# A change to a kernel

A Trainium2 kernel in raw Bass. Each change is traced through the code before it is run; then its result is given, and at the end why.

## The inputs

From the reference program:

~~~python
kernel_name = 'mk_seq_preln_d4_jaxref_r8_b746d8'
~~~

The reference program's inputs, by name, type and shape:

~~~text
L0_attn_x: float32 [8, 512, 128]
L0_attn_ln_gamma: float32 [128]
L0_attn_ln_beta: float32 [128]
L0_attn_w_qkv: float32 [128, 384]
L0_attn_b_qkv: float32 [384]
L0_attn_w_out: float32 [128, 128]
L0_attn_b_out: float32 [128]
L0_ffn_Wg: float32 [16, 128]
L0_ffn_bias_corr: float32 [16]
L0_ffn_W1: float32 [16, 64, 128]
L0_ffn_W2: float32 [16, 128, 64]
L0_ffn_Ws1: float32 [128, 128]
L0_ffn_Ws2: float32 [128, 128]
L1_attn_Wq: float32 [128, 128]
L1_attn_bq: float32 [128]
L1_attn_Wk: float32 [128, 128]
L1_attn_bk: float32 [128]
L1_attn_Wv: float32 [128, 128]
L1_attn_bv: float32 [128]
L1_attn_Wp: float32 [128, 128]
L1_attn_bp: float32 [128]
L1_ffn_Wqkv: float32 [384, 128]
L1_ffn_bqkv: float32 [384]
L1_ffn_Wo: float32 [128, 128]
L1_ffn_bo: float32 [128]
L1_ffn_g1: float32 [128]
L1_ffn_be1: float32 [128]
L1_ffn_g2: float32 [128]
L1_ffn_be2: float32 [128]
L1_ffn_Wg: float32 [8, 128]
L1_ffn_W1: float32 [8, 128, 512]
L1_ffn_b1: float32 [8, 512]
L1_ffn_W2: float32 [8, 512, 128]
L1_ffn_b2: float32 [8, 128]
L2_attn_W_in: float32 [128, 512]
L2_attn_conv_w: float32 [256, 4]
L2_attn_conv_b: float32 [256]
L2_attn_W_x: float32 [256, 33]
L2_attn_w_dt: float32 [256]
L2_attn_b_dt: float32 [256]
L2_attn_A_log: float32 [256, 16]
L2_attn_D: float32 [256]
L2_attn_W_out: float32 [256, 128]
L2_ffn_gate_w: float32 [8, 128]
L2_ffn_expert_bias: float32 [8]
L2_ffn_w_up: float32 [8, 512, 128]
L2_ffn_w_down: float32 [8, 128, 512]
L3_attn_Wq: float32 [128, 128]
L3_attn_bq: float32 [128]
L3_attn_Wk: float32 [128, 128]
L3_attn_bk: float32 [128]
L3_attn_Wv: float32 [128, 128]
L3_attn_bv: float32 [128]
L3_attn_Wo: float32 [128, 128]
L3_ffn_Wr: float32 [8, 128]
L3_ffn_A: float32 [8, 64, 128]
L3_ffn_Bw: float32 [8, 128, 64]
~~~

## The kernel

This version passes the check below. Parts that the changes do not touch are left out, as marked.

~~~python
from contextlib import ExitStack
import concourse.bass as bass
import numpy as np
from concourse import mybir
F32 = mybir.dt.float32
BF16, I32 = mybir.dt.bfloat16, mybir.dt.int32
ALU = mybir.AluOpType
ACT = mybir.ActivationFunctionType
AX = mybir.AxisListType
P = 128
B, T, C = 8, 512, 128
NT = T // P
H, HD = 16, 8
# ... lines 14 to 19 left out
EPS = 1e-5
OFFSET_B, OFFSET_C = 22.0, 40.0
DEPTH = 28
LEAD_IN = 110
HALF = P // 2
# ... lines 25 to 30 stand in the diff
DI, DS, DC = 256, 16, 4
NCH = DI // P
REG = B * T + P
# ... lines 34 to 36 left out
ROW = C + 1
# ... lines 38 to 44 left out
PACK_C = [("win", 512), ("convw", 8), ("convb", 2), ("convr", 1024), ("wxd", 256), ("wxp", 192),
          ("wdt", 2), ("bdt", 2), ("alog", 32), ("dcol", 2), ("wout", 256), ("g2", 128), ("be2", 128)]
# ... lines 47 to 49 left out
PACK_KB = [("identb", 128), ("block", 512), ("prefix", 128), ("ones", 128), ("sel32", 32), ("sel16", 1024),
# ... lines 51 to 56 left out
        self.tensor, self.at, o = tensor, {}, 0
# ... lines 58 to 63 left out
class Chain:
    def __init__(self, sem):
        self.sem, self.n = sem, 0
    def __call__(self, eng, instruction):
        self.n += 1
        instruction.then_inc(self.sem, 1)
        eng.wait_ge(self.sem, self.n)
# ... lines 71 to 112 left out
def build(nc, x, pa, pb, pc, pd, pk, pkb, w1e, w2e, unused, out):
    top = ExitStack()
    with top:
        ROOM = 15000
        def sb(ctx, name, shape, dt=F32):
            return ctx.enter_context(nc.sbuf_tensor(name, shape, dt))
        load_sem = top.enter_context(nc.semaphore("weights_loaded"))
        pool = [top.enter_context(nc.semaphore(f"signal_{i}")) for i in range(136)]
        banks = top.enter_context(nc.psum_tensor("banks", [P, 2, 4, 512], F32))
        kc = Pieces(sb(top, "kc", [P, width(PACK_K)]), PACK_K)
        kb = Pieces(sb(top, "kb", [P, width(PACK_KB)], BF16), PACK_KB)
        ident, identb = kc("ident"), kb("identb")
        mhalf = sb(top, "mhalf", [P, NT])
# ... lines 126 to 146 left out
        class Room:
            def __init__(self, st):
                self.t, self.at = st.buf["room"], 0
            def __call__(self, shape, dt=F32):
# ... lines 151 to 153 left out
                flat = self.t[0:shape[0], self.at:self.at + words]
                self.at += words
                if dt == BF16:
                    flat = flat.bitcast(BF16)
# ... lines 158 to 231 left out
        def norm_gpsimd(st, gp, t=0.0):
# ... lines 233 to 243 left out
        def rep(piece):
            return piece.unsqueeze(1).broadcast_to([P, NT, C])
        def attention_all(tag, xres, w, scale, slot, causal=False, corners=False, swapped=None, double=None, bo=None,
                          load=None, store=None, mixed=None):
            wq, wk, wv, wo, bq, bk, bv = w
            with ExitStack() as ctx:
                def room(name, shape, dt=F32):
                    return sb(ctx, tag + name, shape, dt)
# ... lines 252 to 257 left out
                hT, hT2, oT, onorm = room("hT", [P, T]), room("hT2", [P, T]), room("oT", [P, T]), room("onorm", [P, NT, C])
# ... lines 259 to 262 left out
                flat = banks.rearrange("p a b t -> p (a b) t")
                M, Sc, V, G = flat[:, 0:3, :], flat[:, 3:5, :], flat[:, 5:7, :], flat[:, 7, :]
                used = {}
                def S(name):
                    if name not in used:
                        used[name] = pool[len(used)]
                    return used[name]
# ... lines 270 to 273 left out
                def at(s):
                    return 60.0 + s * slot
                def begin(b):
                    return at(64 * b - LEAD_IN)
# ... lines 278 to 398 left out
                        dve.tensor_tensor(xres[:, b], xres[:, b], g, ALU.add).then_inc(S("x_ready"), 1)
# ... lines 400 to 424 left out
                            gp.tensor_tensor(xres[:, b], xres[:, b], g, ALU.add).then_inc(S("x_ready"), 1)
# ... lines 426 to 531 left out
                def scalar_batch(act, b):
                    t = begin(b)
                    yield t + 8.5
                    act.wait_ge(S("turned"), b + 1)
                    if b:
                        act.wait_ge(S("v_projected"), b)
                    if double:
                        act.activation(hT[:, :], G, ACT.Identity, bias=double[1],
                                       scale=double[0]).then_inc(S("hT_ready"), 1)
                    else:
                        act.activation(hT[:, :], G, ACT.Copy).then_inc(S("hT_ready"), 1)
                    if swapped:
                        yield t + 18.0
                        act.wait_ge(S("rotated"), b + 1)
                        if b:
                            wait_grouped(act, b)
                        act.activation(parts[:, 0], q32[:, :, :], ACT.Copy).then_inc(S("high_ready"), 1)
                    else:
                        for n, bias in enumerate((bq, bk)):
                            yield t + 10.5 + 2.0 * n
                            act.wait_ge(S("qk_projected"), 2 * b + n + 1)
                            if n == 0 and b:
                                wait_grouped(act, b)
                                act.wait_ge(S("rest_ready"), b)
                            act.activation(q32[:, n, :], G, ACT.Identity, bias=bias)
                            i = act.activation(parts[:, 0, n, :], G, ACT.Identity, bias=bias)
                            i.then_inc(S("qk_taken"), 1)
                    yield t + (21.5 if swapped else 16.0)
                    act.wait_ge(S("rest_ready"), b + 1)
                    act.activation(parts[:, 1], r32[:, :, :], ACT.Copy).then_inc(S("mid_ready"), 1)
                    yield at(64 * b + 75)
                    act.wait_ge(S("o_back"), b + 1)
                    if b:
                        act.wait_ge(S("out_projected"), b)
                    act.activation(hT2[:, :], V[:, 1, :], ACT.Copy).then_inc(S("oT_ready"), 1)
# ... lines 567 to 828 left out
                dve.tensor_copy(hT[:, :], bank[:, 0, :]).then_inc(S("hT_ready"), 1)
# ... lines 830 to 880 left out
                dve.tensor_tensor(x_sb[:, :, :], x_sb[:, :, :], tiles(bank[:, 3, :]), ALU.add).then_inc(S("done"), 1)
# ... lines 882 to 886 left out
                    gp.tensor_tensor(hid[:, c, :], relu[:, c % 2, :], relu[:, c % 2, :], ALU.mult).then_inc(S("squared"), 1)
# ... lines 888 to 941 left out
            xres = sb(ctx, "xres", [P, B, NT, C])
# ... lines 943 to 1022 left out
        def units_all(x_view, hold_view, wb, run):
            with ExitStack() as ctx:
                def room(name, shape, dt=F32):
                    return sb(ctx, "u_" + name, shape, dt)
# ... lines 1027 to 1039 left out
                def S(name):
                    if name not in used:
                        used[name] = pool[len(used)]
                    return used[name]
# ... lines 1044 to 1049 left out
                def begin(n):
                    return UNIT * n
# ... lines 1052 to 1222 left out
                def scalar_exps(act, n):
                    t, r = begin(n), n % 2
                    for head in range(SH):
# ... lines 1226 to 1229 left out
                        for j in range(NT):
                            i = act.activation(prob[:, r, head, j * P:(j + 1) * P], Sc[:, head, j * P:(j + 1) * P], ACT.Exp,
                                               bias=neg[:, r, head, j:j + 1], scale=float(SD) ** -0.5)
# ... lines 1233 to 1338 left out
        def blocks_all(tag, blocks, func, w_rows, run, bias):
            columns = 2 * FF + (NF + C if bias else 0)
            with ExitStack() as ctx:
                def room(name, shape, dt=F32):
                    return sb(ctx, tag + name, shape, dt)
                RING = 8
# ... lines 1345 to 1348 left out
                flat = banks.rearrange("p a b t -> p (a b) t")
# ... lines 1350 to 1352 left out
                def S(name):
                    if name not in used:
                        used[name] = pool[len(used)]
                    return used[name]
                link = Chain(S("vector_chain"))
                def at(j):
                    return 16.0 + 3.0 * j
                def wait_back(eng, j):
                    eng.wait_ge(back[j % 4].sem, behind[j % 4] + 16 * (j // 4 + 1))
# ... lines 1362 to 1390 left out
                def sync_blocks(sp):
# ... lines 1392 to 1394 left out
                    for e in range(E8):
                        end = nc.values_load(ends[0:1, e:e + 1], engines=[sp.engine], min_val=0, max_val=E8 * REG - P,
# ... lines 1397 to 1430 left out
                def tensor_ups(pe):
                    for j in range(blocks):
                        yield at(j) + 2.6
                        pe.wait_ge(S("yT"), j + 1)
                        if j >= 3:
                            pe.wait_ge(S("acted"), NF * (j - 2) if bias else j - 2)
# ... lines 1437 to 1440 left out
                def tensor_downs(pe):
                    for j in range(blocks):
                        yield at(j) + 7.0
                        pe.wait_ge(S("acted"), NF * (j + 1) if bias else j + 1)
# ... lines 1445 to 1450 left out
                def scalar_blocks(act):
                    for j in range(blocks):
# ... lines 1453 to 1456 left out
                        if not bias:
                            act.activation(hb[:, j % 3, :], U[:, j % 3, :], func).then_inc(S("acted"), 1)
                            continue
                        for f in range(NF):
                            act.activation(hb[:, j % 3, f * P:(f + 1) * P], U[:, j % 3, f * P:(f + 1) * P], func,
                                           bias=wbuf[:, j % RING, 2 * FF + f:2 * FF + f + 1]).then_inc(S("acted"), 1)
# ... lines 1463 to 1469 left out
                def vector_out(dve):
                    for j in range(blocks):
# ... lines 1472 to 1475 left out
                        if bias:
# ... lines 1477 to 1481 left out
                def all_lanes(name, eng):
                    if name == "vector":
                        return [vector_starts(eng), vector_turns(eng), vector_out(eng)]
                    if name == "gpsimd":
                        return [gpsimd_back(eng)]
                    if name == "scalar":
                        return [scalar_blocks(eng)]
                    if name == "tensor":
                        return [tensor_turns(eng), tensor_ups(eng), tensor_downs(eng)]
                    return [sync_blocks(eng)]
# ... lines 1492 to 1494 left out
        with ExitStack() as ctx:
            w_b = sb(ctx, "w_b", [P, width(PACK_B)])
            wb = Pieces(w_b, PACK_B)
            load_weights([(w_b, pb)], [(w_c, pc)])
# ... lines 1499 to 1520 stand in the diff
                        used[name] = pool[len(used)]
                    return used[name]
                link = Chain(S("vector_chain"))
                def at(k):
                    return 90.0 + STEP * k
                def begin(b):
                    return at(DS * b) - LEAD
                def vector_scan(dve):
                    def inputs(k):
                        b = k // DS
                        dve.wait_ge(S("b_spread"), k + 1)
                        if k % DS == 0:
# ... lines 1533 to 1539 stand in the diff
                            yield at(k) - 3.0
                            inputs(k)
                        if k:
                            for c in range(NCH):
                                yield at(k - 1) + 1.2 * (c + 1)
                                n = NCH * (k - 1) + c
                                dve.wait_ge(S("u_ready"), k)
                                dve.wait_ge(S("decayed"), n + 1)
                                if n >= 4:
                                    dve.wait_ge(S("weighed"), n - 3)
                                dve.tensor_tensor_scan(h[:, n % 4, :], A[:, c, :], u[:, (k - 1) % 3, c, :], 0.0,
                                                       ALU.mult, ALU.add).then_inc(S("scanned"), 1)
                def vector_prepare(dve):
                    yield 0.0
                    taps = wc("convr").rearrange("p (k d) -> p k d", k=DC)
                    dve.tensor_tensor(taps, taps, wc("win")[:, 0:DI].unsqueeze(1).broadcast_to([P, DC, DI]),
# ... lines 1556 to 1569 stand in the diff
                    if b >= 2:
                        dve.wait_ge(S("end_moments"), b - 1)
                    for j in range(NT):
# ... lines 1573 to 1613 stand in the diff
                    dve.wait_ge(S("x_ready"), b + 1)
                    if b:
                        dve.wait_ge(S("moments"), b)
                    for j in range(NT):
                        i = dve.bn_stats(stats[:, j, :], xres[:, b, j, :])
                    i.then_inc(S("counted"), 1)
                    yield t + 0.6
                    dve.wait_ge(S("counted"), b + 1)
                    if b >= 2:
                        dve.wait_ge(S("scaled"), b - 1)
# ... lines 1624 to 1658 stand in the diff
                    for c in range(NCH):
# ... lines 1660 to 1666 stand in the diff
                        dve.wait_ge(S("done"), B)
                def gpsimd_scan(gp):
                    for n in range(NCH * DS * B):
                        k, c = divmod(n, NCH)
                        yield at(k) + 1.2 * (c + 2)
                        gp.wait_ge(S("scanned"), n + 1)
                        if c == 0:
                            gp.wait_ge(S("c_taken"), k + 1)
                        if n >= 6:
                            gp.wait_ge(S("summed"), n - 5)
                        gp.tensor_tensor(hc[:, n % 6, :], h[:, n % 4, :], cs[:, k % 4, :],
                                         ALU.mult).then_inc(S("weighed"), 1)
                def gpsimd_batch(gp, b):
                    t = begin(b)
                    if b == 0:
                        yield t
                        gp.memset(hT[:, 0:DC - 1], 0.0).then_inc(S("padded"), 1)
# ... lines 1684 to 1688 left out
                    gp.tensor_scalar(own[:, 0], mom[:, b % 2, :, 1], EPS, None, ALU.add).then_inc(S("norm_step"), 1)
                    gp.wait_ge(S("norm_step"), 3 * b + 1)
                    gp.tensor_tensor(own[:, 1], own[:, 0], mhalf[:, :], ALU.pow).then_inc(S("norm_step"), 1)
                    gp.wait_ge(S("norm_step"), 3 * b + 2)
# ... lines 1693 to 1715 stand in the diff
                            if n == 0:
                                act.wait_ge(S("a_ready"), 1)
                            if k % DS == 0 and c == 0:
                                act.wait_ge(S("soft"), b + 1)
                            if n >= 2:
                                act.wait_ge(S("scanned"), n - 1)
                            act.activation(A[:, c, :], dt[:, b % 2, c, :], ACT.Exp,
# ... lines 1723 to 1729 stand in the diff
                    for j in range(NT):
# ... lines 1731 to 1789 stand in the diff
                        for c in range(NCH):
                            yield at(k) + 6.8 + 1.2 * c
                            if n == 0 and b:
                                pe.wait_ge(S("y_read"), b)
                            pe.wait_ge(S("weighed"), NCH * k + c + 1)
                            pe.matmul(Y[:, c, :], ident, hc[:, (NCH * k + c) % 6, :], start=n == 0, stop=n == DS - 1,
# ... lines 1796 to 1837 stand in the diff
                        pe.wait_ge(S("powers"), b + 2)
                    for j in range(NT):
                        for c in range(NCH):
                            i = pe.matmul(X[:, 1, j * P:(j + 1) * P], yf[:, c, j * P:(j + 1) * P],
                                          wc("wout")[:, c * P:(c + 1) * P], start=c == 0, stop=c == NCH - 1)
                    i.then_inc(S("out_projected"), 1)
                def sync_loads(sp):
                    tensor, src = later
                    n = tensor.shape[1]
                    for b in range(B):
                        yield float(b)
                        for own, view in zip((back_in, hold_in, xres), views):
# ... lines 1850 to 1852 left out
                        sp.dma_start(tensor[:, a:min(n, a + 2048)], src[:, a:min(n, a + 2048)]).then_inc(S("later_loaded"), 16)
                    sp.wait_ge(S("later_loaded"), 16 * -(-n // 2048))
                def all_lanes(name, eng):
# ... lines 1856 to 1864 stand in the diff
                run_lanes(all_lanes)
        def route_all(xres, w, weights, run):
            with ExitStack() as ctx:
                def room(name, shape, dt=F32):
                    return sb(ctx, "r_" + name, shape, dt)
                ydat, hT = room("ydat", [P, 2, B, NT, ROW]), room("hT", [P, 2, T])
# ... lines 1871 to 1874 left out
                flat = banks.rearrange("p a b t -> p (a b) t")
                used = {}
                def S(name):
                    if name not in used:
                        used[name] = pool[len(used)]
                    return used[name]
                link = Chain(S("vector_chain"))
                row = [P, NT, E8]
                def begin(b):
                    return 13.0 * b
                def vector_set(dve):
                    yield 0.0
                    dve.tensor_copy(run, kc("region")).then_inc(S("counted"), 1)
                    dve.tensor_copy(ydat.rearrange("p k b j c -> p (k b j) c")[:, :, C:ROW].bitcast(I32),
                                    w("ids").bitcast(I32).unsqueeze(2)).then_inc(S("numbered"), 1)
                def vector_batch(dve, b):
                    t, r = begin(b), b % 2
# ... lines 1892 to 1894 left out
                    for j in range(NT):
                        i = dve.bn_stats(stats[:, r, j, :], xres[:, b, j, :])
# ... lines 1897 to 1904 left out
                    dve.tensor_copy(hT[:, r, :], flat[:, 2 * r, :]).then_inc(S("hT_ready"), 1)
# ... lines 1906 to 1909 left out
                    def wide(col):
                        return col.unsqueeze(2).broadcast_to(row)
                    ramp = kc("ramp8").unsqueeze(1).broadcast_to(row)
                    link(dve, dve.tensor_tensor(l, flat[:, 2 * r + 1, 0:NT * E8].rearrange("p (t e) -> p t e", t=NT),
                                                w("eb").unsqueeze(1).broadcast_to(row), ALU.add))
                    link(dve, dve.tensor_reduce(top, l, AX.X, ALU.max))
                    dve.tensor_tensor(c, l, wide(top), ALU.subtract).then_inc(S("centred"), 1)
# ... lines 1917 to 1943 left out
                    dve.tensor_tensor(run, run, flat[:, 2 * r + 1, 96:96 + E8], ALU.add).then_inc(S("counted"), 1)
# ... lines 1945 to 1948 left out
                def gpsimd_batch(gp, b):
                    t, r = begin(b), b % 2
                    veps, rstd, shift, minus = (small[:, r, i] for i in range(4))
# ... lines 1952 to 1955 left out
                    gp.tensor_scalar(veps, mom[:, r, :, 1], EPS, None, ALU.add).then_inc(S("norm_step"), 1)
                    gp.wait_ge(S("norm_step"), 3 * b + 1)
                    gp.tensor_tensor(rstd, veps, mhalf[:, :], ALU.pow).then_inc(S("norm_step"), 1)
                    gp.wait_ge(S("norm_step"), 3 * b + 2)
                    gp.tensor_tensor(shift, mom[:, r, :, 0], rstd, ALU.mult).then_inc(S("norm_step"), 1)
                    gp.wait_ge(S("norm_step"), 3 * b + 3)
                    gp.tensor_scalar(minus, shift, -1.0, None, ALU.mult).then_inc(S("scaled"), 1)
                    yield t + 6.0
                    gp.wait_ge(S("normed"), b + 1)
                    gp.tensor_tensor(xres[:, b], xres[:, b], ydat[:, 0, b, :, 0:C], ALU.add).then_inc(S("based"), 1)
# ... lines 1966 to 1975 left out
                def scalar_batch(act, b):
                    t, r = begin(b), b % 2
                    yield t + 4.0
                    act.wait_ge(S("scaled"), b + 1)
                    for j in range(NT):
                        i = act.activation(ydat[:, 0, b, j, 0:C], xres[:, b, j, :], ACT.Identity, bias=small[:, r, 3, j:j + 1],
                                           scale=small[:, r, 1, j:j + 1])
                    i.then_inc(S("normed"), 1)
                    act.wait_ge(S("normed"), b + 1)
                    act.activation(ydat[:, 1, b, :, 0:C], ydat[:, 0, b, :, 0:C], ACT.Copy).then_inc(S("copied"), 1)
                    yield t + 10.0
                    act.wait_ge(S("centred"), b + 1)
                    act.activation(lg[:, r, 2], lg[:, r, 1], ACT.Exp).then_inc(S("exped"), 1)
                def tensor_batch(pe, b):
# ... lines 1990 to 1992 left out
                    if b >= 2:
                        pe.wait_ge(S("hT_ready"), b - 1)
                    turn(pe, ydat[:, 0, b, :, 0:C], flat[:, 2 * r, :]).then_inc(S("turned"), 1)
                    yield t + 8.0
                    pe.wait_ge(S("hT_ready"), b + 1)
# ... lines 1998 to 2021 left out
        def lora3(st, wc, tag):
            buf, link = st.buf, st.chain["vector"]
            bank = banks[:, st.index]
            x_sb, y_sb, hT, base = buf["x"], buf["y"], buf["hT"], buf["base"]
            room = Room(st)
            mid, gt, cls, big8 = room([P, 4, T]), room([P, 8, E8]), room([P, P]), room([P, 2, 256])
            S = st.signals(tag)
            def vector(dve):
# ... lines 2030 to 2034 left out
                dve.tensor_copy(cls, hT[:, 0:1].broadcast_to([P, P])).then_inc(S("hT_ready"), 1)
# ... lines 2036 to 2041 left out
                dve.tensor_scalar(gt[:, 2], gt[:, 0], gt[:, 6, 0:1], None, ALU.subtract).then_inc(S("centred"), 1)
# ... lines 2043 to 2054 left out
                dve.tensor_tensor(x_sb[:, :, :], base[:, :, :], tiles(bank[:, 2, :]), ALU.add).then_inc(S("done"), 1)
# ... lines 2056 to 2091 left out
        with ExitStack() as ctx:
            wc = Pieces(w_c, PACK_C)
            acoef = sb(ctx, "acoef", [P, NCH * DS])
            xres = sb(ctx, "xres_c", [P, B, NT, C])
# ... lines 2096 to 2114 left out
            with ExitStack() as inner:
                buffers(inner, "l_", False)
                def plan_l(st):
                    last = None
                    for n, b in enumerate(range(st.index, B, 2)):
                        st.buf["x"] = xres[:, b]
                        program, length, done = lora3(st, wd, "lora_%d_" % b)
# ... lines 2122 to 2143 left out
def fixed_tables():
# ... lines 2145 to 2153 left out
    kb = np.concatenate([ident, np.tile(same, (1, 4)), p[:, None] < p[None, :], np.ones((P, P)),
# ... lines 2155 to 2181 left out
        return np.ascontiguousarray(np.concatenate([pieces[name] for name, _ in pack], 1))
# ... lines 2183 to 2247 left out
~~~

## The check

Each version is built for the chip and then run in the instruction-level simulator with its race detector on. The run must end, and the outputs must be finite and agree with the reference within bounds. A version can fail by a data race, a semaphore race, a deadlock, NaN or inf, wrong values, a read of memory that it has not written, or a refusal by the build. The simulator fills memory that was never written with NaN and refuses most reads of bytes that still belong to an earlier tile.

## Change 1, to the kernel above

~~~diff
--- before.py
+++ after.py
@@ -25,6 +25,9 @@
 LAST = HALF - 1
 LOG1P = [0.999999969882, -0.499994931336, 0.33319096488, -0.248429790329, 0.191059928245,
          -0.13663213965, 0.0782255570325, -0.0295049865433, 0.00523262925133]
+ROOTS = [r for r in np.roots(LOG1P[::-1]) if r.imag > 0]
+LEADS = [LOG1P[-1]] + [1.0] * (len(ROOTS) - 1)
+QUADS = [(c ** 0.5, -(c ** 0.5) * r.real, c * r.imag ** 2) for c, r in zip(LEADS, ROOTS)]
 E0, I0 = 16, 64
 E8, FF, NF = 8, 512, 4
 SB, SH, SD = 8, 4, 32
@@ -1499,22 +1502,25 @@
             units_all(x1, x2, wb, run_counts[:, 0])
             blocks_all("b_", BLOCKS_1, ACT.Relu, w1e, run_counts[:, 0], True)
         def mamba_all(xres, wc, wconv, acoef, views, later):
-            STEP, LEAD = 4.0, 66.0
+            STEP, LEAD = 4.0, 70.0
+            POLY, SOFT = (53.5, 55.5, 56.8, 58.9), 60.2
             with ExitStack() as ctx:
                 def room(name, shape, dt=F32):
                     return sb(ctx, "m_" + name, shape, dt)
                 xs, zs, dt, dtx = (room(n, [P, 2, NCH, T]) for n in ("xs", "zs", "dt", "dtx"))
                 mag, pos, q = (room(n, [P, NCH, T]) for n in ("mag", "pos", "q"))
+                NQ = len(QUADS)
+                sq, shift = room("sq", [P, NQ, NCH, T]), room("shift", [P, NQ])
                 u, h, hc = room("u", [P, 3, NCH, T]), room("h", [P, 4, T]), room("hc", [P, 6, T])
                 cs, yf = room("cs", [P, 4, T]), room("yf", [P, NCH, T])
                 hT, y = room("hT", [P, DC - 1 + T]), room("y", [P, NT, C])
                 back_in, hold_in = room("back_in", [P, B, NT, C]), room("hold_in", [P, B, NT, C])
                 stats1, mom1, small1 = (room(n, [P, 2, *s]) for n, s in (("stats1", (NT, 6)), ("mom1", (NT, 2)),
-                                                                         ("small1", (2, NT))))
+                                                                         ("small1", (4, NT))))
                 G, mid, rest = room("G", [96, 2, T], BF16), room("mid", [96, T], BF16), room("rest", [96, T])
                 stats, mom, small = room("stats", [P, NT, 6]), room("mom", [P, 2, NT, 2]), room("small", [P, 2, 4, NT])
                 flat = banks.rearrange("p a b t -> p (a b) t")
-                Y, Bs, Cs, A, X = flat[:, 0:2, :], flat[:, 2, :], flat[:, 3, :], flat[:, 4:6, :], flat[:, 6:8, :]
+                Y, R, A, X = flat[:, 0:2, :], flat[:, 2:4, :], flat[:, 4:6, :], flat[:, 6:8, :]
                 used = {}
                 def S(name):
                     if name not in used:
@@ -1533,7 +1539,7 @@
                             dve.wait_ge(S("dtx_ready"), b + 1)
                         if k >= 3:
                             dve.wait_ge(S("scanned"), NCH * (k - 2))
-                        dve.tensor_tensor(u[:, k % 3], dtx[:, b % 2], Bs.unsqueeze(1).broadcast_to([P, NCH, T]),
+                        dve.tensor_tensor(u[:, k % 3], dtx[:, b % 2], R[:, k % 2, :].unsqueeze(1).broadcast_to([P, NCH, T]),
                                           ALU.mult).then_inc(S("u_ready"), 1)
                     for k in range(DS * B + 1):
                         if k < DS * B:
@@ -1556,14 +1562,19 @@
                                       ALU.mult).then_inc(S("taps"), 1)
                     dve.wait_ge(S("a_exped"), 1)
                     dve.tensor_scalar(acoef[:, :], acoef[:, :], -1.0, None, ALU.mult).then_inc(S("a_ready"), 1)
+                def gpsimd_prepare(gp):
+                    yield 0.0
+                    for n in range(NQ):
+                        i = gp.memset(shift[:, n:n + 1], QUADS[n][1])
+                    i.then_inc(S("shifts"), 1)
                 def scalar_prepare(act):
                     yield 0.0
                     act.activation(acoef[:, :], wc("alog"), ACT.Exp).then_inc(S("a_exped"), 1)
                 def end_at(b):
-                    return (1.0 + 7.0 * b, 6.0 + 10.5 * (b > 0) + 7.0 * b - 7.0 * (b > 0)) if b < 4 else (begin(b) - 14.0, begin(b) - 9.0)
+                    return 1.0 if b == 0 else begin(0) + 2.0 + 3.0 * (b - 1)
                 def vector_end(dve, b):
-                    g, (early, late) = back_in[:, b], end_at(b)
-                    yield early
+                    g = back_in[:, b]
+                    yield end_at(b)
                     dve.wait_ge(S("end_loaded_%d" % b), 48)
                     dve.tensor_tensor(g, g, hold_in[:, b], ALU.add).then_inc(S("end_summed"), 1)
                     dve.wait_ge(S("end_summed"), b + 1)
@@ -1573,41 +1584,38 @@
                         i = dve.bn_stats(stats1[:, b % 2, j, :], g[:, j, :])
                     link(dve, i)
                     if b >= 2:
-                        dve.wait_ge(S("end_scaled"), b - 1)
+                        dve.wait_ge(S("end_shift"), b - 1)
                     for j in range(NT):
                         i = dve.bn_aggr(mom1[:, b % 2, j, :], stats1[:, b % 2, j, :])
                     i.then_inc(S("end_moments"), 1)
-                    yield late
-                    dve.wait_ge(S("end_rstd"), b + 1)
-                    for j in range(NT):
-                        i = dve.tensor_scalar(g[:, j, :], g[:, j, :], mom1[:, b % 2, j, 0:1], small1[:, b % 2, 1, j:j + 1],
-                                              ALU.subtract, ALU.mult)
-                    i.then_inc(S("end_scaled"), 1)
-                    if b < 4:
-                        dve.wait_ge(S("end_scaled"), b + 1)
-                        link(dve, dve.tensor_tensor(g, g, rep(wc("g2")), ALU.mult))
-                        dve.wait_ge(S("end_based"), b + 1)
-                        dve.tensor_tensor(xres[:, b], g, xres[:, b], ALU.add).then_inc(S("x_ready"), 1)
+                    yield end_at(b) + 5.5
+                    dve.wait_ge(S("end_scaled"), b + 1)
+                    link(dve, dve.tensor_tensor(g, g, rep(wc("g2")), ALU.mult))
+                    dve.wait_ge(S("end_based"), b + 1)
+                    dve.tensor_tensor(xres[:, b], g, xres[:, b], ALU.add).then_inc(S("x_ready"), 1)
                 def gpsimd_end(gp, b):
-                    g, (early, late) = back_in[:, b], end_at(b)
-                    yield early + 0.2
+                    own = small1[:, b % 2]
+                    yield end_at(b) - 0.3
                     gp.wait_ge(S("end_loaded_%d" % b), 48)
                     gp.tensor_tensor(xres[:, b], xres[:, b], rep(wc("be2")), ALU.add).then_inc(S("end_based"), 1)
-                    yield early + 2.5
+                    yield end_at(b) + 2.5
                     gp.wait_ge(S("end_moments"), b + 1)
                     if b >= 2:
                         gp.wait_ge(S("end_scaled"), b - 1)
-                    gp.tensor_scalar(small1[:, b % 2, 0], mom1[:, b % 2, :, 1], EPS, None, ALU.add).then_inc(S("end_step"), 1)
-                    gp.wait_ge(S("end_step"), b + 1)
-                    gp.tensor_tensor(small1[:, b % 2, 1], small1[:, b % 2, 0], mhalf[:, :], ALU.pow).then_inc(S("end_rstd"), 1)
-                    if b >= 4:
-                        yield late + 1.3
-                        gp.wait_ge(S("end_scaled"), b + 1)
-                        gp.tensor_tensor(g, g, rep(wc("g2")), ALU.mult).then_inc(S("end_weighed"), 1)
-                        gp.wait_ge(S("end_weighed"), b - 3)
-                        gp.wait_ge(S("end_based"), b + 1)
-                        gp.wait_ge(S("x_ready"), b)
-                        gp.tensor_tensor(xres[:, b], g, xres[:, b], ALU.add).then_inc(S("x_ready"), 1)
+                    gp.tensor_scalar(own[:, 0], mom1[:, b % 2, :, 1], EPS, None, ALU.add).then_inc(S("end_step"), 1)
+                    gp.wait_ge(S("end_step"), 3 * b + 1)
+                    gp.tensor_tensor(own[:, 1], own[:, 0], mhalf[:, :], ALU.pow).then_inc(S("end_step"), 1)
+                    gp.wait_ge(S("end_step"), 3 * b + 2)
+                    gp.tensor_tensor(own[:, 2], mom1[:, b % 2, :, 0], own[:, 1], ALU.mult).then_inc(S("end_step"), 1)
+                    gp.wait_ge(S("end_step"), 3 * b + 3)
+                    gp.tensor_scalar(own[:, 3], own[:, 2], -1.0, None, ALU.mult).then_inc(S("end_shift"), 1)
+                def scalar_end(act, b):
+                    g, own = back_in[:, b], small1[:, b % 2]
+                    yield end_at(b) + 4.0
+                    act.wait_ge(S("end_shift"), b + 1)
+                    for j in range(NT):
+                        i = act.activation(g[:, j, :], g[:, j, :], ACT.Identity, bias=own[:, 3, j:j + 1], scale=own[:, 1, j:j + 1])
+                    i.then_inc(S("end_scaled"), 1)
                 def vector_batch(dve, b):
                     t = begin(b)
                     yield t
@@ -1624,35 +1632,30 @@
                     for j in range(NT):
                         i = dve.bn_aggr(mom[:, b % 2, j, :], stats[:, j, :])
                     i.then_inc(S("moments"), 1)
-                    yield t + 37.5
+                    yield t + 47.5
                     dve.wait_ge(S("high_part"), b + 1)
                     if b:
                         dve.wait_ge(S("parted"), b)
                     dve.tensor_tensor(rest[:, :], X[0:96, 0, :], G[:, b % 2, :], ALU.subtract).then_inc(S("rest"), 1)
-                    for n, factor in enumerate(LOG1P[::-1]):
-                        yield t + 40.0 + 1.3 * n
-                        if n == 0:
-                            dve.wait_ge(S("e_ready"), b + 1)
-                            if b:
-                                dve.wait_ge(S("soft"), b)
-                            i = dve.tensor_scalar(q[:, :, :], X[:, :, :], factor, None, ALU.mult)
-                        else:
-                            dve.wait_ge(S("poly"), (len(LOG1P) - 1) * b + n)
-                            i = dve.scalar_tensor_tensor(q[:, :, :], q[:, :, :], factor, X[:, :, :], ALU.add, ALU.mult)
-                        i.then_inc(S("poly" if n < len(LOG1P) - 1 else "powers"), 1)
-                    yield t + 52.0
+                    for n in range(NQ):
+                        yield t + POLY[n]
+                        dve.wait_ge(S("squared"), NQ * b + n + 1)
+                        if n == 0 and b:
+                            dve.wait_ge(S("soft"), b)
+                        if n:
+                            dve.wait_ge(S("poly"), (NQ - 1) * b + n)
+                        i = dve.scalar_tensor_tensor(q[:, :, :], sq[:, n], QUADS[n][2], q[:, :, :] if n else X[:, :, :],
+                                                     ALU.add, ALU.mult)
+                        i.then_inc(S("poly" if n < NQ - 1 else "powers"), 1)
+                    yield t + SOFT
                     dve.wait_ge(S("powers"), b + 1)
                     dve.wait_ge(S("pos_ready"), b + 1)
                     if b >= 2:
                         dve.wait_ge(S("decayed"), NCH * DS * (b - 1))
                         dve.wait_ge(S("dtx_ready"), b - 1)
                     dve.tensor_tensor(dt[:, b % 2], pos[:, :, :], q[:, :, :], ALU.add).then_inc(S("soft"), 1)
-                    yield t + 52.5
-                    dve.wait_ge(S("mid_part"), b + 1)
-                    dve.tensor_tensor(G[64:96, b % 2, :], rest[64:96, :], mid[64:96, :],
-                                      ALU.subtract).then_inc(S("parted"), 1)
                     end = at(DS * (b + 1))
-                    yield end + 5.0
+                    yield end + 6.5
                     dve.wait_ge(S("summed"), NCH * DS * (b + 1))
                     if b:
                         dve.wait_ge(S("out_projected"), b)
@@ -1660,7 +1663,7 @@
                         i = dve.scalar_tensor_tensor(yf[:, c, :], xs[:, b % 2, c, :], wc("dcol")[:, c:c + 1], Y[:, c, :],
                                                      ALU.mult, ALU.add)
                     i.then_inc(S("y_read"), 1)
-                    yield end + 11.0
+                    yield end + 13.0
                     dve.wait_ge(S("out_projected"), b + 1)
                     dve.tensor_tensor(xres[:, b, :, :], xres[:, b, :, :], tiles(X[:, 1, :]), ALU.add).then_inc(S("done"), 1)
                     if b == B - 1:
@@ -1693,23 +1696,27 @@
                     gp.tensor_tensor(own[:, 2], mom[:, b % 2, :, 0], own[:, 1], ALU.mult).then_inc(S("norm_step"), 1)
                     gp.wait_ge(S("norm_step"), 3 * b + 3)
                     gp.tensor_scalar(own[:, 3], own[:, 2], -1.0, None, ALU.mult).then_inc(S("scaled"), 1)
-                    yield t + 53.5
+                    yield t + 59.8
+                    gp.wait_ge(S("mid_part"), b + 1)
+                    gp.tensor_tensor(G[64:96, b % 2, :], rest[64:96, :], mid[64:96, :],
+                                     ALU.subtract).then_inc(S("parted"), 1)
+                    yield t + 60.7
                     gp.wait_ge(S("soft"), b + 1)
                     gp.wait_ge(S("silu"), 4 * b + 2)
                     if b >= 2:
                         gp.wait_ge(S("u_ready"), DS * (b - 1))
                     gp.tensor_tensor(dtx[:, b % 2], dt[:, b % 2], xs[:, b % 2], ALU.mult).then_inc(S("dtx_ready"), 1)
-                    yield at(DS * (b + 1)) + 6.5
+                    yield at(DS * (b + 1)) + 7.5
                     gp.wait_ge(S("y_read"), b + 1)
                     gp.tensor_tensor(yf[:, :, :], yf[:, :, :], zs[:, b % 2], ALU.mult).then_inc(S("gated"), 1)
                 def scalar_scan(act):
                     for k in range(DS * B):
                         b = k // DS
-                        yield at(k) - 2.8
+                        yield at(k) - 5.5
                         act.wait_ge(S("c_spread"), k + 1)
                         if k >= 4:
                             act.wait_ge(S("weighed"), NCH * (k - 3))
-                        act.activation(cs[:, k % 4, :], Cs, ACT.Copy).then_inc(S("c_taken"), 1)
+                        act.activation(cs[:, k % 4, :], R[:, (k + 1) % 2, :], ACT.Copy).then_inc(S("c_taken"), 1)
                         for c in range(NCH):
                             yield at(k) + 1.2 * (c + 1) - 3.4
                             n = NCH * k + c
@@ -1723,7 +1730,7 @@
                                            scale=acoef[:, c * DS + k % DS:c * DS + k % DS + 1]).then_inc(S("decayed"), 1)
                 def scalar_batch(act, b):
                     t, own = begin(b), small[:, b % 2]
-                    yield t + 3.0
+                    yield t + 5.2
                     act.wait_ge(S("scaled"), b + 1)
                     if b:
                         act.wait_ge(S("turned"), b)
@@ -1731,59 +1738,74 @@
                         i = act.activation(y[:, j, :], xres[:, b, j, :], ACT.Identity, bias=own[:, 3, j:j + 1],
                                            scale=own[:, 1, j:j + 1])
                     i.then_inc(S("normed"), 1)
-                    yield t + 6.5
+                    yield t + 9.2
                     act.wait_ge(S("turned"), b + 1)
                     act.activation(hT[:, DC - 1:DC - 1 + T], X[:, 0, :], ACT.Copy).then_inc(S("hT_ready"), 1)
-                    yield t + 30.5
-                    if b >= 2:
-                        act.wait_ge(S("gated"), b - 1)
                     for n in range(4):
+                        if n % 2 == 0:
+                            yield t + (29.2, 37.2)[n // 2]
+                        if n == 2 and b >= 2:
+                            act.wait_ge(S("gated"), b - 1)
                         act.wait_ge(S("in_projected"), 4 * b + n + 1)
                         target, c = (xs, n) if n < 2 else (zs, n - 2)
+                        if n < 2 and b >= 2:
+                            act.wait_ge(S("y_read"), b - 1)
                         bias = wc("convb")[:, c:c + 1] if n < 2 else 0.0
-                        act.activation(target[:, b % 2, c, :], X[:, 1 - c, :], ACT.Silu, bias=bias).then_inc(S("silu"), 1)
-                    yield t + 34.5
+                        act.activation(target[:, b % 2, c, :], X[:, c, :], ACT.Silu, bias=bias).then_inc(S("silu"), 1)
+                    yield t + 45.2
+                    act.wait_ge(S("bc_projected"), b + 1)
+                    if b >= 2:
+                        act.wait_ge(S("c_spread"), DS * (b - 1))
+                    act.activation(G[:, b % 2, :], X[0:96, 0, :], ACT.Copy).then_inc(S("high_part"), 1)
                     act.wait_ge(S("dt_projected"), b + 1)
                     for c in range(NCH):
                         i = act.activation(mag[:, c, :], X[:, 1, :], ACT.Abs, bias=wc("bdt")[:, c:c + 1],
                                            scale=wc("wdt")[:, c:c + 1])
                     i.then_inc(S("mag_ready"), 1)
+                    yield t + 49.2
                     if b:
                         act.wait_ge(S("soft"), b)
                     for c in range(NCH):
                         i = act.activation(pos[:, c, :], X[:, 1, :], ACT.Relu, bias=wc("bdt")[:, c:c + 1],
                                            scale=wc("wdt")[:, c:c + 1])
                     i.then_inc(S("pos_ready"), 1)
-                    yield t + 36.5
-                    act.wait_ge(S("bc_projected"), b + 1)
-                    if b >= 2:
-                        act.wait_ge(S("c_spread"), DS * (b - 1))
-                    act.activation(G[:, b % 2, :], X[0:96, 0, :], ACT.Copy).then_inc(S("high_part"), 1)
-                    yield t + 38.5
                     act.wait_ge(S("mag_ready"), b + 1)
                     act.wait_ge(S("pos_ready"), b + 1)
                     act.wait_ge(S("rest"), b + 1)
                     act.activation(X[:, :, :], mag[:, :, :], ACT.Exp, scale=-1.0).then_inc(S("e_ready"), 1)
-                    yield t + 39.5
+                    for n in range(NQ):
+                        if n in (1, 3):
+                            yield t + (53.2 if n == 1 else 57.2)
+                        if n == 0:
+                            act.wait_ge(S("e_ready"), b + 1)
+                            act.wait_ge(S("shifts"), 1)
+                        act.activation(sq[:, n], X[:, :, :], ACT.Square, bias=shift[:, n:n + 1],
+                                       scale=QUADS[n][0]).then_inc(S("squared"), 1)
                     act.wait_ge(S("rest"), b + 1)
                     act.activation(G[32:64, b % 2, :], rest[32:64, :], ACT.Copy)
                     act.activation(mid[64:96, :], rest[64:96, :], ACT.Copy).then_inc(S("mid_part"), 1)
                 def tensor_scan(pe):
-                    def spread(k):
+                    def spread_b(k):
                         b, n = divmod(k, DS)
                         if n == 0:
                             pe.wait_ge(S("parted"), b + 1)
                         if k:
+                            pe.wait_ge(S("c_taken"), k)
+                        pe.matmul(R[:, k % 2, :], kb("sel32", 96)[:, n:n + 1].broadcast_to([96, P]), G[:, b % 2, :],
+                                  start=True, stop=True).then_inc(S("b_spread"), 1)
+                    for k in range(DS * B):
+                        b, n = divmod(k, DS)
+                        if k == 0:
+                            yield at(k) - 8.2
+                            spread_b(0)
+                        yield at(k) - 5.6
+                        if k:
                             pe.wait_ge(S("u_ready"), k)
-                        pe.matmul(Bs, kb("sel32", 96)[:, n:n + 1].broadcast_to([96, P]), G[:, b % 2, :], start=True,
-                                  stop=True).then_inc(S("b_spread"), 1)
-                        if k:
-                            pe.wait_ge(S("c_taken"), k)
-                        pe.matmul(Cs, kb("sel32", 96)[:, DS + n:DS + n + 1].broadcast_to([96, P]), G[:, b % 2, :],
-                                  start=True, stop=True).then_inc(S("c_spread"), 1)
-                    for k in range(DS * B):
-                        yield at(k) - 3.4
-                        spread(k)
+                        pe.matmul(R[:, (k + 1) % 2, :], kb("sel32", 96)[:, DS + n:DS + n + 1].broadcast_to([96, P]),
+                                  G[:, b % 2, :], start=True, stop=True).then_inc(S("c_spread"), 1)
+                        if k < DS * B - 1:
+                            yield at(k) - 4.2
+                            spread_b(k + 1)
                 def tensor_sums(pe):
                     for k in range(DS * B):
                         b, n = divmod(k, DS)
@@ -1796,42 +1818,42 @@
                                       skip_group_check=True).then_inc(S("summed"), 1)
                 def tensor_batch(pe, b):
                     t = begin(b)
-                    yield t + 5.0
+                    yield t + 7.0
                     pe.wait_ge(S("normed"), b + 1)
                     if b:
                         pe.wait_ge(S("powers"), b)
                     turn(pe, y, X[:, 0, :]).then_inc(S("turned"), 1)
-                    yield t + 15.6
-                    pe.wait_ge(S("hT_ready"), b + 1)
-                    if b == 0:
-                        pe.wait_ge(S("padded"), 1)
-                        pe.wait_ge(S("taps"), 1)
-                    if b >= 2:
-                        pe.wait_ge(S("done"), b - 1)
                     for n in range(NCH * DC):
                         c, d = divmod(n, DC)
-                        yield t + 15.7 + 2.0 * n
-                        i = pe.matmul(X[:, 1 - c, :], wconv[:, d * DI + c * P:d * DI + (c + 1) * P], hT[:, d:d + T],
+                        yield t + 10.6 + 4.0 * (n // 2) + 2.4 * (n % 2)
+                        if n == 0:
+                            pe.wait_ge(S("hT_ready"), b + 1)
+                            if b == 0:
+                                pe.wait_ge(S("padded"), 1)
+                                pe.wait_ge(S("taps"), 1)
+                        if n == DC and b >= 2:
+                            pe.wait_ge(S("done"), b - 1)
+                        i = pe.matmul(X[:, c, :], wconv[:, d * DI + c * P:d * DI + (c + 1) * P], hT[:, d:d + T],
                                       start=d == 0, stop=d == DC - 1)
                         if d == DC - 1:
                             i.then_inc(S("in_projected"), 1)
                     for c in range(NCH):
-                        yield t + 31.5 + 0.8 * c
+                        yield t + 31.1 + 1.9 * c
                         pe.wait_ge(S("silu"), 4 * b + c + 1)
-                        pe.matmul(X[:, 1 - c, :], wc("win")[:, DI + c * P:DI + (c + 1) * P], hT[:, DC - 1:DC - 1 + T],
+                        pe.matmul(X[:, c, :], wc("win")[:, DI + c * P:DI + (c + 1) * P], hT[:, DC - 1:DC - 1 + T],
                                   start=True, stop=True).then_inc(S("in_projected"), 1)
-                    yield t + 33.5
+                    yield t + 39.0
                     pe.wait_ge(S("silu"), 4 * b + 3)
+                    for c in range(NCH):
+                        i = pe.matmul(X[0:96, 0, :], wc("wxp")[:, c * 96:(c + 1) * 96], xs[:, b % 2, c, :],
+                                      start=c == 0, stop=c == NCH - 1)
+                    i.then_inc(S("bc_projected"), 1)
+                    yield t + 41.0
+                    pe.wait_ge(S("silu"), 4 * b + 4)
                     for c in range(NCH):
                         i = pe.matmul(X[:, 1, :], wc("wxd")[:, c * P:(c + 1) * P], xs[:, b % 2, c, :],
                                       start=c == 0, stop=c == NCH - 1)
                     i.then_inc(S("dt_projected"), 1)
-                    yield t + 35.0
-                    pe.wait_ge(S("silu"), 4 * b + 4)
-                    for c in range(NCH):
-                        i = pe.matmul(X[0:96, 0, :], wc("wxp")[:, c * 96:(c + 1) * 96], xs[:, b % 2, c, :],
-                                      start=c == 0, stop=c == NCH - 1)
-                    i.then_inc(S("bc_projected"), 1)
                     yield at(DS * (b + 1)) + 9.0
                     pe.wait_ge(S("gated"), b + 1)
                     if b < B - 1:
@@ -1856,9 +1878,9 @@
                     if name == "vector":
                         return [vector_prepare(eng), vector_scan(eng)] + [part(eng, b) for b in range(B) for part in (vector_end, vector_batch)]
                     if name == "gpsimd":
-                        return [gpsimd_scan(eng)] + [part(eng, b) for b in range(B) for part in (gpsimd_end, gpsimd_batch)]
+                        return [gpsimd_prepare(eng), gpsimd_scan(eng)] + [part(eng, b) for b in range(B) for part in (gpsimd_end, gpsimd_batch)]
                     if name == "scalar":
-                        return [scalar_prepare(eng), scalar_scan(eng)] + [scalar_batch(eng, b) for b in range(B)]
+                        return [scalar_prepare(eng), scalar_scan(eng)] + [part(eng, b) for b in range(B) for part in (scalar_end, scalar_batch)]
                     if name == "tensor":
                         return [tensor_scan(eng), tensor_sums(eng)] + [tensor_batch(eng, b) for b in range(B)]
                     return [sync_loads(eng)]
~~~

### Trace

1. Hunks in diff order.
- Constants: `ROOTS`, `LEADS`, `QUADS` are derived from `LOG1P`.
- `mamba_all` head: LEAD 66→70, `POLY`, `SOFT`, new SBUF `sq` and `shift`, `small1` grows from 2 to 4 rows, `Bs`/`Cs` become `R` (banks 2, 3).
- Scan input: u reads `R[:, k % 2]`.
- Prepare and end: new `gpsimd_prepare` (`shifts`). The normalisation moves to ACT as `scalar_end` (`end_shift`, `end_scaled`), and `end_at` is changed.
- `vector_batch`: four quadratic steps replace nine Horner steps; `parted` leaves DVE for GpSimd.
- `scalar_scan`: reads `R[:, (k + 1) % 2]`.
- `scalar_batch`: silu banks, `high_part`, mag and pos are reordered; Squares raise `squared`.
- `tensor_scan`: split into B and C spreads.
- `tensor_batch`: conv c goes to `X[:, c]`, bc before dt, `done` wait moved to n == DC.
- `all_lanes`: new lanes.

2. Are there really four quadratics for the four entries of `POLY`? The degree-8 polynomial has alternating signs, so every term is positive for negative x and no negative root exists. Sampled values: 0.693 at 1, about 0.61 at 1.5, 0.60 at 2, 1.15 at 2.5, 4.9 at 3. No sampled value crosses zero, so four conjugate pairs are expected and NQ = 4. Each quad is (√c·e − √c·Re)² + c·Im², which equals c((e−Re)² + Im²). Only the first has c = LOG1P[-1]. The n = 0 step is (sq0 + k)·X, which supplies the leading factor e; later steps multiply q. The product is e·p(e), the old value. Rounding stays at fp32 size. The numbers close.

3. Operands. ACT Square reads PSUM X and writes SBUF `sq`, with a `[P,1]` bias and a float scale: legal. `shift` is written by `gp.memset` in four columns and `shifts` is raised on the last; ACT has `act.wait_ge(S("shifts"), 1)` before the first Square. GpSimd's new `parted` uses only G, rest and mid, all in SBUF. The step n = 0 on DVE has only one PSUM tensor input.

4. Space. `sq` is 4·2·512·4 = 16384 bytes per partition. The mamba rooms sum to about 145 KiB and `xres_c` adds 16 KiB. `w_c` is 10176 bytes. The widths of kc, of kb's tail and of the `later` tensor are left out, so the total cannot be formed.

5. R ring. PE order is B0, C0, B1, C1, and so on. B(k) is in R[k%2] and C(k) in R[(k+1)%2]. For k = 0: B0 in R0, C0 in R1. B1 in R1 waits `c_taken` ≥ 1, so C0 was read. C1 in R0 waits `u_ready` ≥ 1, so B0 was read. At k = 17: C17 in R0 overwrites B16 and waits `u_ready` ≥ 17; B18 in R0 waits `c_taken` ≥ 18. At k = 127 the guard `k < DS * B - 1` stops B128. Could ACT and DVE read one R bank together? Every overwrite waits for its bank's one reader, and the next reader waits for that overwrite. Closed.

6. Deadlock in the scan. C(k) at at(k)−5.6 needs u(k−1) at at(k)−7. The cs copy at −5.5 needs C(k). B(k+1) at −4.2 needs the cs copy. u(k) at −3 needs B(k) at −8.2. The ACT lane goes back slightly, from −1.0 to −1.5 relative to at(k), but B(k+2) at −0.2 still follows. At a batch edge B(16b) lies at t+61.8, after `parted` at t+59.8 (t is begin(b)). No cycle.

7. End phase. `end_step` gets three increments per batch, matching waits 3b+1, 3b+2 and 3b+3; the fourth operation raises `end_shift`. DVE rewrites `mom1` for b ≥ 2 after `end_shift` ≥ b−1. GpSimd rewrites `small1` after `end_scaled` ≥ b−1. ACT's in-place scaling waits `end_shift` ≥ b+1, which follows `end_moments`, so DVE's reads are over. DVE waits `end_scaled` before multiplying by g2. For b = 7 the times are 40, 42.5, 44, 45.5: ordered. `x_ready` now has only DVE as source and reaches 8.

8. X banks, batch b. Turn into X0 waits `powers` ≥ b. Conv c = 0 overwrites X0 after `hT_ready`. Conv c = 1 writes X1 from t+18.6 and waits `done` ≥ b−1, while that `done` is issued at t+19. Is that a cycle? That `done` needs the out projection at t+15, which needs `gated` at t+13.5 and `y_read` at t+12.5. The DVE scan inputs at t+19 need a B spread at t+13.8. None needs PE work after 18.6. Closed.

9. z projections wait silu 4b+1 and 4b+2. bc waits 4b+3 before overwriting X0; dt waits 4b+4 for X1. xs for b ≥ 2 waits `y_read` ≥ b−1, which through summed, weighed, scanned and u_ready also covers GpSimd's old read of xs for dtx. zs waits `gated` ≥ b−1 at n == 2. Exp writes X after `rest`, with high_part, mag and pos earlier on ACT.

10. rest, mid, G. GpSimd writes G[64:96] after `mid_part`; ACT raised that after waiting `rest`, so DVE's read of G is finished. The next DVE write of rest waits `parted` ≥ b, and ACT's next write of mid waits that `rest`. PE waits `parted` before spreading. The moved instruction is covered.

11. Polynomial counts. `squared` reaches 4b+4, `poly` 3b+3. sq is rewritten after ACT has waited `soft` ≥ b, which follows every DVE read of it. Issue order: Squares at 49.2, 53.2, 53.2, 57.2; DVE at 53.5, 55.5, 56.8, 58.9. `powers` follows `squared` 4b+4, so PE's next write of X finds every ACT read finished.

12. One overlap remains. DVE's n = 0 step reads `X[:, :, :]` after `squared` ≥ 4b+1 only, while ACT's Squares 1 to 3 read the same banks 6 and 7. Nothing orders these reads. The Trainium skill's PSUM page says ScalarE reads with VectorE reads on one bank and quadrant collide on silicon. Both accesses are reads, so no byte depends on their order, and the values a simulator returns do not change. Whether its conflict check counts two reads is not shown by the printed lines. This does not close.

13. Weighing. Counts, ring, buffer reuse and issue orders all close. The riskiest new access is ACT's Squares reading X beside DVE's first polynomial step; as a write hazard it is closed by `dve.wait_ge(S("squared"), NQ * b + n + 1)` for the last n before `powers`. The leftover doubts are a bank conflict between two reads (B), then the unsummed 16 KiB (H). A pass is the likelier forecast.

Verdict before the run: it passes the check (chance of passing: 66 in 100).

### Result

The version failed with a data race.

~~~text
PsumBankConflict: PSUM bank conflict (core 0): DVE READ(banks) and the earlier Activation READ(banks) both use PSUM bank 6, partitions 0-31, and nothing orders them: the earlier instruction is Activation instruction #1784 and engine DVE is only synchronized with Activation instructions through #1781.
Prior Instruction I-26245 : ACT Activation out=[dt.float32@m_sq_set+3072:[[4096, 128], [1, 1024]]] in=[dt.float32@banks_set+3072:[[4096, 128], [1, 1024]], dt.float32@m_shift_set+3:[[4, 128], [1, 1]], 1, 0] func=ActivationFunctionType.Square  update:S[signal_22]++1
Current Instruction I-23365 : DVE TensorScalarPtr wait:S[signal_22]>=1 out=[dt.float32@m_q_set:[[1024, 128], [1, 1024]]] in=[dt.float32@m_sq_set:[[4096, 128], [1, 1024]], 0.002262631069976448, dt.float32@banks_set+3072:[[4096, 128], [1, 1024]]] op0=AluOpType.add reverse0=False op1=AluOpType.mult reverse1=False apply_transpose=False is_tensor_scalar_addr=False is_scalar_tensor_tensor=True is_tensor_tensor_scan=False negate_second_output=False  update:S[signal_23]++1
~~~

## Trying a fix

Step 12 found this. DVE instruction I-23365 is the polynomial's first step: it waits for `signal_22`, that is `squared`, >= 1, and reads `X` in bank 6. ACT's I-26245, instruction #1784, is Square n = 3 on the same bank, and DVE is synchronized only through #1781. An SBUF copy of e in `mag` serves both; waiting for all four Squares would stall the scans.

~~~diff
--- before.py
+++ after.py
@@ -1645,5 +1645,5 @@
                         if n:
                             dve.wait_ge(S("poly"), (NQ - 1) * b + n)
-                        i = dve.scalar_tensor_tensor(q[:, :, :], sq[:, n], QUADS[n][2], q[:, :, :] if n else X[:, :, :],
+                        i = dve.scalar_tensor_tensor(q[:, :, :], sq[:, n], QUADS[n][2], q[:, :, :] if n else mag[:, :, :],
                                                      ALU.add, ALU.mult)
                         i.then_inc(S("poly" if n < NQ - 1 else "powers"), 1)
@@ -1759,4 +1759,6 @@
                     act.activation(G[:, b % 2, :], X[0:96, 0, :], ACT.Copy).then_inc(S("high_part"), 1)
                     act.wait_ge(S("dt_projected"), b + 1)
+                    if b:
+                        act.wait_ge(S("soft"), b)
                     for c in range(NCH):
                         i = act.activation(mag[:, c, :], X[:, 1, :], ACT.Abs, bias=wc("bdt")[:, c:c + 1],
@@ -1764,6 +1766,4 @@
                     i.then_inc(S("mag_ready"), 1)
                     yield t + 49.2
-                    if b:
-                        act.wait_ge(S("soft"), b)
                     for c in range(NCH):
                         i = act.activation(pos[:, c, :], X[:, 1, :], ACT.Relu, bias=wc("bdt")[:, c:c + 1],
@@ -1773,5 +1773,5 @@
                     act.wait_ge(S("pos_ready"), b + 1)
                     act.wait_ge(S("rest"), b + 1)
-                    act.activation(X[:, :, :], mag[:, :, :], ACT.Exp, scale=-1.0).then_inc(S("e_ready"), 1)
+                    act.activation(mag[:, :, :], mag[:, :, :], ACT.Exp, scale=-1.0).then_inc(S("e_ready"), 1)
                     for n in range(NQ):
                         if n in (1, 3):
@@ -1780,5 +1780,5 @@
                             act.wait_ge(S("e_ready"), b + 1)
                             act.wait_ge(S("shifts"), 1)
-                        act.activation(sq[:, n], X[:, :, :], ACT.Square, bias=shift[:, n:n + 1],
+                        act.activation(sq[:, n], mag[:, :, :], ACT.Square, bias=shift[:, n:n + 1],
                                        scale=QUADS[n][0]).then_inc(S("squared"), 1)
                     act.wait_ge(S("rest"), b + 1)
~~~

Exp now works in place on `mag`, after `mag_ready`, and the Squares and DVE's first step read SBUF, where these two engines' reads need no order. The new hazard, the next batch's Abs over DVE's read of `mag`, is closed by the `soft` wait moved ahead of it. Issue times, counts and space stay as they were, and PE's wait for `powers` still covers every ACT read of `X`. What remains is a fault that the first message hid. Chance of passing: 82 in 100.

The patched version failed with a data race.

~~~text
RaceCondition: Serialization hazard (Pool instruction with Q7 core 0 reading SBUF partitions 64-79 then Pool instruction with Q7 core 4 reading SBUF partitions 64-79): the earlier instruction is Pool instruction #531 and engine Pool is only synchronized with Pool instructions through #530 when the current instruction issues; two Q7 cores both reading, or both writing, the same 16 SBUF partitions at the same time can corrupt data and hang the Pool engine (seen on trn2 hardware). Make the Pool engine wait for the earlier instruction's completion before it issues the current one.
Earlier instruction:
I-25158 :  PL TensorTensor wait:S[signal_43]>=1 out=[dt.bfloat16@m_G_set+65536:[[1024, 32], [1, 512]]] in=[dt.float32@m_rest_set+32768:[[512, 32], [1, 512]], dt.bfloat16@m_mid_set+32768:[[512, 32], [1, 512]]] op=AluOpType.subtract  update:S[signal_33]++1
Current instruction:
[cut]
~~~

### A second try, on top of the first

The bank conflict is gone; another fault that it hid now shows. Pool instruction #531, I-25158, is the new `gp.tensor_tensor(G[64:96, ...])`: it waits for `mid_part` >= 1 and raises `parted`. Its operands start at partition 64, so Q7 core 0 serves 64-79, while in an instruction that starts at 0 core 4 does. Pool is synchronized only through #530. The current instruction is cut; it is likely the `dtx` product, which waits for `soft` and `silu`, never `parted`. In later batches `gpsimd_scan` also issues products just before and after. The line that moved this subtraction to Pool is the fault. A wait or an explicit drain on Pool would be needed on both sides; DVE has no such cores, so it takes the subtraction back, between the last polynomial step and `SOFT`.

~~~diff
--- before.py
+++ after.py
@@ -1648,4 +1648,8 @@
                                                      ALU.add, ALU.mult)
                         i.then_inc(S("poly" if n < NQ - 1 else "powers"), 1)
+                    yield t + 59.8
+                    dve.wait_ge(S("mid_part"), b + 1)
+                    dve.tensor_tensor(G[64:96, b % 2, :], rest[64:96, :], mid[64:96, :],
+                                      ALU.subtract).then_inc(S("parted"), 1)
                     yield t + SOFT
                     dve.wait_ge(S("powers"), b + 1)
@@ -1697,8 +1701,4 @@
                     gp.wait_ge(S("norm_step"), 3 * b + 3)
                     gp.tensor_scalar(own[:, 3], own[:, 2], -1.0, None, ALU.mult).then_inc(S("scaled"), 1)
-                    yield t + 59.8
-                    gp.wait_ge(S("mid_part"), b + 1)
-                    gp.tensor_tensor(G[64:96, b % 2, :], rest[64:96, :], mid[64:96, :],
-                                     ALU.subtract).then_inc(S("parted"), 1)
                     yield t + 60.7
                     gp.wait_ge(S("soft"), b + 1)
~~~

Every printed Pool instruction of this phase then starts at partition 0. DVE at t + 59.8 waits for ACT's group at t + 57.2, whose own scan waits name earlier DVE scans, and PE's first spread at t + 61.8 still follows `parted`, so no cycle forms. Each batch raises `parted` once, as before, and no space is added. The risk is a third fault in later batches, which neither run has been shown to reach. Chance of passing: 84 in 100.

The patched version passed the check.

The run confirms both patches together, not on a chip. They cure both faults. Given up are `X` as the store of e and Pool's share of the `parted` work, which DVE takes back at t + 59.8. Exp's wait for `rest` guarded its write to `X` and could now go. The stall that the first try names would be a deadlock from batch 1 on, since ACT's decays at t + 55.8 wait for scans that DVE issues after t + 53.5.

## Why change 1 failed

The deciding rule for the first fault is on the Trainium skill's PSUM page and in the message: two engines in one bank and quadrant must be ordered, reads included. The earlier kernel was protected because after `e_ready` only DVE read `X`.

A chip can be harmed wherever the two reads overlap in time: the page measured ScalarE-read against VectorE-read raising the collision error, with mostly wrong data for the colliding readers. This kernel on a chip: not run.

The second fault has its own rule. The Q7 cores are counted from the start partition of the operand, and, as the Trainium skill's GPSIMD Engine Reference says, consecutive Pool instructions are no barrier between cores. The hazard is real on trn2. Before the change the subtraction ran on DVE, and the printed Pool instructions of this phase all started at partition 0.

The trace in hindsight. Step 12 found the exact pair and cited the right rule, then discounted it with "Both accesses are reads, so no byte depends on their order". That is false by the page it had just cited, which includes reads against reads. Its remark that the printed lines do not show whether the check counts two reads is true, but the page's rule was reason enough to expect a failure. Step 13 then called the Squares closed "as a write hazard" by a wait for the last n, which orders nothing for the read at n = 0, and ranked a pass first.

The second fault was missed outright. Step 3 asked of GpSimd's new subtraction only whether its operands lie in SBUF. Step 10 ended with "The moved instruction is covered" after checking the waits between engines, and neither looked at start partition 64 against the Pool instructions beside it.

Step 11 covers reuse of `sq` and PE's next write, and holds for those. The recounted figures in steps 2, 4, 7 and 8 stand. The space doubt did not materialise, since the patched version passes with the same `sq`.

To carry over. When a chain on one engine is split so that ScalarE and VectorE both read a PSUM tile, compare each wait with the last access by the other engine to that bank and quadrant. Two reads must be ordered just as a read and a write. When an instruction moves to Pool, compare its start partition with those of the Pool instructions before and after it.
